# Two-layer graph network: degree-normalised convolution, then gated graph attention

A Trainium2 kernel in raw Bass, and a series of changes to it. Each change is traced through the code, then its result is given.

For 4096 nodes of 256 features, a first phase loads 32 row tiles of `x` and `adj`, keeps `x` times `W0` in `gst`, transposes the adjacency into bytes in `adjT`, and counts `deg`. Layer 0 accumulates the adjacency times `gst`, split into `ghi` and `glo`, in PSUM; `finish0` scales that sum by `dinv`, adds the node's own row times `kself`, bias, ReLU and residual, normalises the row and writes it to `x1p`, which is then stored to DRAM, as a high part and a remainder. Layer 1 runs 8 blocks of 32 steps: the scalar and vector engines build the weights `em`, split them into `ehi` and `elo`, and the tensor engine accumulates an attention sum and a plain neighbour sum, while the epilogue of the previous block is spread over the first 20 steps. Every engine has its own program, and counted semaphores order all accesses to the rings of two or four slots.

## The inputs

The reference program's inputs, by name, type and shape:

~~~text
x: float32 [4096, 256]
adj: float32 [4096, 4096]
L0_gnn_W: float32 [256, 256]
L0_gnn_b: float32 [256]
L1_gnn_W_sa: float32 [256, 256]
L1_gnn_a_sa: float32 [1, 512]
L1_gnn_W_gcnb: float32 [256, 256]
L1_gnn_b_gcnb: float32 [256]
L1_gnn_Wa: float32 [1, 512]
L1_gnn_ba: float32 [1]
L1_gnn_Wb: float32 [1, 512]
L1_gnn_bb: float32 [1]
~~~

## The kernel

This version passes the check below.

~~~python
from contextlib import ExitStack
import concourse.bass as bass
from concourse import mybir
ALU = mybir.AluOpType
ACT = mybir.ActivationFunctionType
F32 = mybir.dt.float32
F32R = mybir.dt.float32r
BF16 = mybir.dt.bfloat16
U8 = mybir.dt.uint8
P = 128
CHUNK = 512
TPB = CHUNK // P
EPS_NORM = 1e-5
EPS_SUM = 1e-5
SLOPE = 0.01
RAW_SLOTS = 4
XS_SLOTS = 4
EM_SLOTS = 4
EH_SLOTS = 4
AF_SLOTS = 4
EPI_FROM = 4
EPI_EVERY = 3
PEELED = 20
def two_layer_graph_kernel(nc, x, adj, W0, b0, Wsa, asa, Wg, bg, Wa, ba, Wb, bb, out):
    N, D = x.shape
    NT = N // P
    NB = N // CHUNK
    KC = D // P
    QB = NT // 4
    HALF = N // 2
    STEPS = NT
    x1_dram = nc.dram_tensor("x1_parts", [N, 2 * D], F32, kind="Internal").ap()
    sl_dram = nc.dram_tensor("s_left", [N, 1], F32, kind="Internal").ap()
    with ExitStack() as ctx:
        place = [(nc.sbuf_base + 31) // 32 * 32]
        def sb(name, shape, dt, at=None):
            size = 1
            for n in shape[1:]:
                size *= n
            size = (size * mybir.dt.size(dt) + 31) // 32 * 32
            if at is None:
                at = place[0]
                place[0] += size
            assert at + size <= nc.sbuf_usable_end, (name, at + size - nc.sbuf_usable_end)
            return nc.alloc_sbuf_tensor_at(name, shape, dt, offset=at), at, at + size
        def keep(name, shape, dt):
            return sb(name, shape, dt)[0]
        def sem(name):
            return ctx.enter_context(nc.semaphore(name))
        adjT, _, _ = sb("adjT", [P, NB, STEPS, CHUNK], U8)
        ident_b = keep("ident_b", [P, P], BF16)
        ident_f = keep("ident_f", [P, P], F32)
        ones_f = keep("ones_f", [P, P], F32)
        degh = keep("degh", [P, NT, 2], F32)
        deg = keep("deg", [P, NT], F32)
        dinv = keep("dinv", [P, NT], F32)
        kself = keep("kself", [P, NT], F32)
        dots = keep("dots", [P, NT, 4], F32)
        nsr = keep("nsr", [P, NT], F32)
        qsr = keep("qsr", [P, NT], F32)
        esl = keep("esl", [P, NT], F32)
        epsrow = keep("epsrow", [P, NT], F32)
        gatex = keep("gatex", [P, NT, 2], F32)
        consts = keep("consts", [P, 4], F32)
        gbias = keep("gbias", [P, 2], F32)
        stats = keep("stats", [P, 2, 6], F32)
        mv = keep("mv", [P, 2, 2], F32)
        vare = keep("vare", [P, 2], F32)
        rstd = keep("rstd", [P, 2], F32)
        lg = keep("lg", [P, 2, 2], F32)
        eg = keep("eg", [P, 2, 2], F32)
        gc = keep("gc", [P, 2, 2], F32)
        gr = keep("gr", [P, 2, 2], F32)
        den_sb = keep("den_sb", [P, TPB], F32)
        Wsa_sb = keep("Wsa_sb", [P, KC, D], F32)
        Wg_sb = keep("Wg_sb", [P, KC, D + 2], F32)
        bgB = keep("bgB", [P, D], F32)
        b0B = keep("b0B", [P, D], F32)
        VB = keep("VB", [P, 4, D], F32)
        base = place[0]
        gst, _, e_g = sb("gst", [P, NT, D], F32)
        ghi, _, _ = sb("ghi", [P, NT, D], F32R, at=base)
        raw, a_raw, _ = sb("raw", [P, RAW_SLOTS, HALF], F32)
        glo, _, _ = sb("glo", [P, NT, D], F32R, at=a_raw)
        W0_sb, a_w0, _ = sb("W0_sb", [P, KC, D], F32)
        xin, _, _ = sb("xin", [P, 2, D], F32)
        x1p, _, e1 = sb("x1p", [P, 2, 2 * D], F32R, at=a_w0)
        assert e1 <= place[0]
        xT, _, _ = sb("xT", [P, 2, D], F32)
        junk, a_junk, _ = sb("junk", [P, 2, HALF], U8)
        ghs, _, e1 = sb("ghs", [P, 2, D], F32R, at=a_junk)
        u, _, e1 = sb("u", [P, 2, D], F32, at=e1)
        assert e1 <= place[0]
        af0, a_af0, _ = sb("af0", [P, 2, CHUNK], F32R)
        aB, _, e1 = sb("aB", [P, 2, D], F32, at=a_af0)
        diag, _, e1 = sb("diag", [P, 4, P], F32, at=e1)
        assert e1 <= place[0]
        xres, _, _ = sb("xres", [P, 2, D], F32)
        djunk, _, _ = sb("djunk", [P, D], F32)
        place[0] = base
        xs, _, _ = sb("xs", [P, XS_SLOTS, 2 * D], F32R)
        af, _, _ = sb("af", [P, AF_SLOTS, CHUNK], F32R)
        e1x, _, _ = sb("e1x", [P, 2, CHUNK], F32)
        em, _, _ = sb("em", [P, EM_SLOTS, CHUNK], F32)
        ehi, _, _ = sb("ehi", [P, EH_SLOTS, CHUNK], F32R)
        elo, _, _ = sb("elo", [P, EH_SLOTS, CHUNK], F32R)
        slB, _, _ = sb("slB", [P, NB, CHUNK], F32)
        acc, _, _ = sb("acc", [P, CHUNK], F32)
        otA, _, _ = sb("otA", [P, KC, CHUNK], F32)
        otE, _, _ = sb("otE", [P, KC, CHUNK], F32)
        xe, _, _ = sb("xe", [P, 2, 2 * D], F32)
        w, _, _ = sb("w", [P, 2, D], F32)
        r, _, _ = sb("r", [P, 2, D], F32)
        res, _, _ = sb("res", [P, 2, D], F32)
        bank = [ctx.enter_context(nc.psum_tensor(f"bank{i}", [P, CHUNK], F32)) for i in range(8)]
        turned = [bank[q][:, :].bitcast(BF16).rearrange("p (j i) -> p j i", j=QB) for q in range(4)]
        xT_ps, xw_ps, prep_ps = bank[4], bank[5], bank[6]
        accA, accE = bank[0:2], bank[2:4]
        qE, qA = [bank[4], bank[6]], [bank[5], bank[7]]
        den_ps = bank[4]
        s_const = sem("s_const")
        s_past = sem("s_past")
        s_w = sem("s_w")
        s_w2 = sem("s_w2")
        s_prep = sem("s_prep")
        s_prep_pe = sem("s_prep_pe")
        s_raw = [sem(f"s_raw{i}") for i in range(RAW_SLOTS)]
        s_xin = [sem(f"s_xin{i}") for i in range(2)]
        s_xT = sem("s_xT")
        s_xTc = sem("s_xTc")
        s_xw = sem("s_xw")
        s_turn = [sem(f"s_turn{q}") for q in range(4)]
        s_at = [sem(f"s_at{q}") for q in range(4)]
        s_degh = sem("s_degh")
        s_deg = sem("s_deg")
        s_dinv = sem("s_dinv")
        s_kself = sem("s_kself")
        s_gst = sem("s_gst")
        s_ghs = sem("s_ghs")
        s_glo = sem("s_glo")
        s_ghi = sem("s_ghi")
        s_af0 = sem("s_af0")
        s_l0 = sem("s_l0")
        s_free0 = sem("s_free0")
        s_c0 = sem("s_c0")
        s_rstd0 = sem("s_rstd0")
        s_xres = [sem(f"s_xres{i}") for i in range(2)]
        s_x1 = sem("s_x1")
        s_dots = sem("s_dots")
        s_x1out = [sem(f"s_x1out{i}") for i in range(2)]
        s_slout = sem("s_slout")
        s_tab = sem("s_tab")
        s_tabe = sem("s_tabe")
        s_slB = sem("s_slB")
        s_xs = [sem(f"s_xs{i}") for i in range(XS_SLOTS)]
        s_af = sem("s_af")
        s_afu = sem("s_afu")
        s_e1 = sem("s_e1")
        s_em = sem("s_em")
        s_ehi = sem("s_ehi")
        s_elo = sem("s_elo")
        s_rs = sem("s_rs")
        s_step = sem("s_step")
        s_otA = sem("s_otA")
        s_otE = sem("s_otE")
        s_denp = sem("s_denp")
        s_den = sem("s_den")
        s_q = sem("s_q")
        s_qr = sem("s_qr")
        s_lg = sem("s_lg")
        s_eg = sem("s_eg")
        s_w1 = sem("s_w1")
        s_c1 = sem("s_c1")
        s_th = sem("s_th")
        s_mv = sem("s_mv")
        s_rstd1 = sem("s_rstd1")
        s_res = sem("s_res")
        s_xe = [sem(f"s_xe{i}") for i in range(2)]
        s_out = [sem(f"s_out{i}") for i in range(2)]
        def on_all(row):
            return row.broadcast_to([P, row.shape[-1]])
        def past(eng):
            eng.sem_inc(s_past, 1)
        block = ctx.enter_context(nc.Block())
        @block.sync
        def _(sp):
            def load_tile(ib, t, first):
                nt = ib * TPB + t
                if not (first and t < 2):
                    sp.wait_ge(s_xT, nt - 1)
                past(sp)
                sp.dma_start(xin[:, t % 2, :], x[bass.ds(nt * P, P), :]).then_inc(s_xin[t % 2], 16)
                for h in range(2):
                    slot = (2 * t + h) % RAW_SLOTS
                    if not (first and t < 2):
                        sp.wait_ge(s_turn[2 * h + 1], nt - 1)
                        past(sp)
                        sp.wait_ge(s_degh, 2 * nt + h - 3)
                    past(sp)
                    sp.dma_start(raw[:, slot, :], adj[bass.ds(nt * P, P), h * HALF:(h + 1) * HALF])\
                        .then_inc(s_raw[slot], 16)
            sp.dma_start(W0_sb[:, :, :], W0.rearrange("(c p) n -> p c n", p=P)).then_inc(s_w, 16)
            sp.dma_start(Wsa_sb[:, :, :], Wsa.rearrange("(c p) n -> p c n", p=P)).then_inc(s_w, 16)
            for a in range(2):
                sp.dma_start(aB[:, a, :], on_all(asa[:, a * D:(a + 1) * D])).then_inc(s_w, 16)
            for t in range(TPB):
                load_tile(0, t, True)
            for a, v in enumerate((Wa, Wb)):
                sp.dma_start(VB[:, 2 + a, :], on_all(v[:, D:2 * D])).then_inc(s_w2, 16)
                sp.dma_start(Wg_sb[:, :, D + a:D + a + 1],
                             v[0:1, 0:D].rearrange("o (c p) -> p c o", p=P),
                             allow_slow_non_contiguous=True).then_inc(s_w2, 16)
            sp.dma_start(Wg_sb[:, :, 0:D], Wg.rearrange("(c p) n -> p c n", p=P)).then_inc(s_w2, 16)
            sp.dma_start(b0B[:, :], on_all(b0.rearrange("(o n) -> o n", o=1))).then_inc(s_w2, 16)
            sp.dma_start(bgB[:, :], on_all(bg.rearrange("(o n) -> o n", o=1))).then_inc(s_w2, 16)
            for a, v in enumerate((ba, bb)):
                sp.dma_start(gbias[:, a:a + 1], on_all(v.rearrange("(o n) -> o n", o=1)))\
                    .then_inc(s_w2, 16)
            with sp.Fori(1, NB) as ib:
                for t in range(TPB):
                    load_tile(ib, t, False)
            def res_in(ib, t, first):
                nt = ib * TPB + t
                if not (first and t < 2):
                    sp.wait_ge(s_dots, nt - 1)
                past(sp)
                sp.dma_start(xres[:, t % 2, :], x[bass.ds(nt * P, P), :]).then_inc(s_xres[t % 2], 16)
            def x1_out(ib, t):
                nt = ib * TPB + t
                sp.wait_ge(s_x1, nt + 1)
                past(sp)
                sp.dma_start(x1_dram[bass.ds(nt * P, P), :], x1p[:, t % 2, :].bitcast(F32))\
                    .then_inc(s_x1out[t % 2], 16)
                sp.wait_ge(s_dots, nt + 1)
                past(sp)
                sp.dma_start(sl_dram[bass.ds(nt * P, P), :], dots[:, bass.ds(nt, 1), 0:1]
                             .rearrange("p a b -> p (a b)")).then_inc(s_slout, 16)
            for t in range(TPB):
                if t >= 2:
                    x1_out(0, t - 2)
                res_in(0, t, True)
            with sp.Fori(1, NB) as ib:
                for t in range(TPB):
                    x1_out(ib - 1 if t < 2 else ib, (t + 2) % TPB)
                    res_in(ib, t, False)
            for t in range(2, TPB):
                x1_out(NB - 1, t)
            for i in range(2):
                sp.wait_ge(s_x1out[i], 16 * NT // 2)
            sp.wait_ge(s_slout, 16 * NT)
            sp.wait_ge(s_tabe, 2)
            sp.wait_ge(s_tab, 4)
            def xs_in(n, jt, k, first):
                if not first:
                    sp.wait_ge(s_step, n - XS_SLOTS + 1)
                past(sp)
                sp.dma_start(xs[:, k % XS_SLOTS, :].bitcast(F32), x1_dram[bass.ds(jt * P, P), :])\
                    .then_inc(s_xs[k % XS_SLOTS], 16)
            def xe_in(ibp, t, first):
                nt = ibp * TPB + t
                if not (first and t < 2):
                    sp.wait_ge(s_mv, nt - 1)
                past(sp)
                sp.dma_start(xe[:, t % 2, :], x1_dram[bass.ds(nt * P, P), :]).then_inc(s_xe[t % 2], 16)
            def res_out(ibp, t):
                nt = ibp * TPB + t
                sp.wait_ge(s_res, nt + 1)
                past(sp)
                sp.dma_start(out[bass.ds(nt * P, P), :], res[:, t % 2, :]).then_inc(s_out[t % 2], 16)
            for k in range(XS_SLOTS):
                if k < 2:
                    sp.dma_start(slB[:, k, :], on_all(sl_dram[k * CHUNK:(k + 1) * CHUNK, :].rearrange("n o -> o n"))).then_inc(s_slB, 16)
                xs_in(k, k, k, True)
            for k in range(2, NB):
                sp.dma_start(slB[:, k, :], on_all(sl_dram[k * CHUNK:(k + 1) * CHUNK, :].rearrange("n o -> o n"))).then_inc(s_slB, 16)
            with sp.Fori(XS_SLOTS // XS_SLOTS, STEPS // XS_SLOTS) as four:
                jt = four * XS_SLOTS
                for k in range(XS_SLOTS):
                    xs_in(jt + k, jt + k, k, False)
            def block_streams(p, first):
                n0 = p * STEPS + STEPS
                for k in range(PEELED):
                    xs_in(n0 + k, k, k, False)
                    if k % EPI_EVERY == 0 and k // EPI_EVERY < TPB:
                        xe_in(p, k // EPI_EVERY, first)
                    if k >= EPI_FROM + 7 and (k - EPI_FROM - 7) % EPI_EVERY == 0 and (k - EPI_FROM - 7) // EPI_EVERY < TPB - 1:
                        res_out(p, (k - EPI_FROM - 7) // EPI_EVERY)
                with sp.Fori(PEELED // XS_SLOTS, STEPS // XS_SLOTS) as four:
                    jt = four * XS_SLOTS
                    for k in range(XS_SLOTS):
                        xs_in(n0 + jt + k, jt + k, k, False)
                res_out(p, TPB - 1)
            block_streams(0, True)
            with sp.Fori(1, NB - 1) as p:
                block_streams(p, False)
            for t in range(TPB):
                xe_in(NB - 1, t, False)
                if t > 0:
                    res_out(NB - 1, t - 1)
            res_out(NB - 1, TPB - 1)
            for i in range(2):
                sp.wait_ge(s_out[i], 16 * NT // 2)
        @block.gpsimd
        def _(pool):
            for tile in (ident_f, ident_b):
                pool.memset(tile[:, :], 0.0).then_inc(s_const, 1)
            pool.memset(ones_f[:, :], 1.0).then_inc(s_const, 1)
            for c, v in enumerate((-0.5, -1.0, EPS_NORM)):
                pool.memset(consts[:, c:c + 1], v).then_inc(s_const, 1)
            pool.wait_ge(s_const, 6)
            for tile in (ident_f, ident_b):
                pool.affine_select(out=tile[:, :], in_=tile[:, :], compare_op=ALU.not_equal, fill=1.0,
                                   base=0, pattern=[[-1, P]], channel_multiplier=1).then_inc(s_const, 1)
            with pool.Fori(0, NT) as nt:
                pool.wait_ge(s_deg, nt + 1)
                pool.tensor_tensor(dinv[:, bass.ds(nt, 1)], deg[:, bass.ds(nt, 1)], consts[:, 1:2], ALU.pow)\
                    .then_inc(s_dinv, 1)
            pool.wait_ge(s_dinv, NT)
            pool.tensor_tensor(kself[:, :], ones_f[:, 0:NT], dinv[:, :], ALU.add).then_inc(s_kself, 1)
            def norm_scale(i, seen, done, count):
                pool.wait_ge(seen, count + 1)
                pool.tensor_tensor(vare[:, i:i + 1], mv[:, i, 1:2], consts[:, 2:3], ALU.add).then_inc(done, 1)
                pool.wait_ge(done, 2 * count + 1)
                pool.tensor_tensor(rstd[:, i:i + 1], vare[:, i:i + 1], consts[:, 0:1], ALU.pow).then_inc(done, 1)
            with pool.Fori(0, NT // 2) as pair:
                nt = pair * 2
                for i in range(2):
                    pool.wait_ge(s_c0, TILE0 * (nt + i) + AGGR0)
                    pool.tensor_tensor(vare[:, i:i + 1], mv[:, i, 1:2], consts[:, 2:3], ALU.add)\
                        .then_inc(s_rstd0, 1)
                    pool.wait_ge(s_rstd0, 2 * (nt + i) + 1)
                    pool.tensor_tensor(rstd[:, i:i + 1], vare[:, i:i + 1], consts[:, 0:1], ALU.pow)\
                        .then_inc(s_rstd0, 1)
            def sum_first(n, ib_first, p):
                if not ib_first:
                    pool.wait_ge(s_denp, p + 1)
                pool.wait_ge(s_em, n + 1)
                if not ib_first:
                    pool.wait_ge(s_rs, n)
                past(pool)
                pool.tensor_copy(acc[:, :], em[:, 0, :]).then_inc(s_rs, 1)
            def sum_step(n, k):
                pool.wait_ge(s_em, n + 1)
                pool.wait_ge(s_rs, n)
                pool.tensor_tensor(acc[:, :], acc[:, :], em[:, k % EM_SLOTS, :], ALU.add).then_inc(s_rs, 1)
            sum_first(0, True, None)
            for k in range(1, EM_SLOTS):
                sum_step(k, k)
            with pool.Fori(EM_SLOTS // EM_SLOTS, STEPS // EM_SLOTS) as four:
                jt = four * EM_SLOTS
                for k in range(EM_SLOTS):
                    sum_step(jt + k, k)
            with pool.Fori(0, NB - 1) as p:
                n0 = p * STEPS + STEPS
                for k in range(PEELED):
                    if k == 0:
                        sum_first(n0, False, p)
                    else:
                        sum_step(n0 + k, k)
                    if k >= EPI_FROM + 3 and (k - EPI_FROM - 3) % EPI_EVERY == 0 and (k - EPI_FROM - 3) // EPI_EVERY < TPB:
                        t = (k - EPI_FROM - 3) // EPI_EVERY
                        norm_scale(t % 2, s_mv, s_rstd1, p * TPB + t)
                with pool.Fori(PEELED // EM_SLOTS, STEPS // EM_SLOTS) as four:
                    jt = four * EM_SLOTS
                    for k in range(EM_SLOTS):
                        sum_step(n0 + jt + k, k)
            for t in range(TPB):
                norm_scale(t % 2, s_mv, s_rstd1, (NB - 1) * TPB + t)
        @block.scalar
        def _(act):
            def load_tile(ib, t, first):
                nt = ib * TPB + t
                for h in range(2):
                    slot = (2 * t + h) % RAW_SLOTS
                    act.wait_ge(s_raw[slot], 32 * ib + 16 * (t // 2) + 16)
                    if not (first and t == 0):
                        act.wait_ge(s_degh, 2 * nt + h - 1)
                    past(act)
                    act.activation(junk[:, h, :], raw[:, slot, :], ACT.Copy,
                                   accum_out=degh[:, bass.ds(nt, 1), h:h + 1]).then_inc(s_degh, 1)
                    if h == 0:
                        act.wait_ge(s_xT, nt + 1)
                        if not (first and t < 2):
                            act.wait_ge(s_xw, nt - 1)
                        act.copy(xT[:, t % 2, :], xT_ps[:, 0:D]).then_inc(s_xTc, 1)
                act.wait_ge(s_turn[3], nt + 1)
                act.copy(adjT[:, bass.ds(ib, 1), 3 * QB:4 * QB, t * P:(t + 1) * P]
                         .rearrange("p a j i -> p (a j) i"), turned[3]).then_inc(s_at[3], 1)
            for t in range(TPB):
                load_tile(0, t, True)
            with act.Fori(1, NB) as ib:
                for t in range(TPB):
                    load_tile(ib, t, False)
            def g_high(jt):
                act.wait_ge(s_glo, jt + 1)
                act.copy(ghi[:, bass.ds(jt, 1), :], gst[:, bass.ds(jt, 1), :]).then_inc(s_ghi, 1)
            def chunk0(n, ib, jt, k, first):
                if not first:
                    act.wait_ge(s_l0, n - 1)
                act.copy(af0[:, k, :], adjT[:, bass.ds(ib, 1), bass.ds(jt, 1), :]
                         .rearrange("p a b i -> p (a b i)")).then_inc(s_af0, 1)
            act.wait_ge(s_gst, NT)
            for q in range(4):
                act.wait_ge(s_at[q], NT)
            for k in range(2):
                g_high(k)
                chunk0(k, 0, k, k, True)
            with act.Fori(2 // 2, STEPS // 2) as pair:
                jt = pair * 2
                for k in range(2):
                    g_high(jt + k)
                    chunk0(jt + k, 0, jt + k, k, False)
            with act.Fori(1, NB) as ib:
                with act.Fori(0, STEPS // 2) as pair:
                    jt = pair * 2
                    for k in range(2):
                        chunk0(ib * STEPS + jt + k, ib, jt + k, k, False)
            act.wait_ge(s_dots, NT)
            act.activation(qsr[:, :], dots[:, :, 1], ACT.Exp, scale=-SLOPE).then_inc(s_tabe, 1)
            act.activation(esl[:, :], dots[:, :, 0], ACT.Exp, scale=SLOPE).then_inc(s_tabe, 1)
            act.wait_ge(s_tab, 1)
            act.wait_ge(s_l0, NB * STEPS)
            for i in range(2):
                act.wait_ge(s_x1out[i], 16 * NT // 2)
            def step(n, ib, jt, k, first, last_high=True):
                if not first:
                    act.wait_ge(s_afu, n - AF_SLOTS + 1)
                chunk = adjT[:, bass.ds(ib, 1), bass.ds(jt, 1), :].rearrange("p a b i -> p (a b i)")
                act.copy(af[:, k % AF_SLOTS, :], chunk).then_inc(s_af, 1)
                act.activation(e1x[:, k % 2, :], slB[:, bass.ds(ib, 1), :].rearrange("p a i -> p (a i)"),
                               ACT.Exp, bias=nsr[:, bass.ds(jt, 1)], scale=SLOPE - 1.0).then_inc(s_e1, 1)
                if last_high:
                    high(n, k, first)
            def high(n, k, first):
                act.wait_ge(s_em, n)
                if not first:
                    act.wait_ge(s_step, n - EH_SLOTS + 1)
                act.copy(ehi[:, (k - 1) % EH_SLOTS, :], em[:, (k - 1) % EM_SLOTS, :]).then_inc(s_ehi, 1)
            act.wait_ge(s_slB, 16 * NB)
            for k in range(4):
                step(k, 0, k, k, True, last_high=k > 0)
            with act.Fori(4 // 4, STEPS // 4) as four:
                jt = four * 4
                for k in range(4):
                    step(jt + k, 0, jt + k, k, False)
            def copy_A(count):
                for c in range(KC):
                    if c == 0:
                        act.wait_ge(s_step, (count + 1) * STEPS)
                        if not isinstance(count, int) or count > 0:
                            act.wait_ge(s_q, count * TPB)
                    act.copy(otA[:, c, :], accA[c][:, :]).then_inc(s_otA, 1)
            def gates(nt, i):
                act.wait_ge(s_lg, nt + 1)
                act.activation(eg[:, i, :], lg[:, i, :], ACT.Exp, scale=-1.0).then_inc(s_eg, 1)
            def tanh(nt, i):
                act.wait_ge(s_w1, nt + 1)
                act.activation(w[:, i, :], w[:, i, :], ACT.Tanh, scale=0.5).then_inc(s_th, 1)
            with act.Fori(0, NB - 1) as p:
                n0 = p * STEPS + STEPS
                for k in range(PEELED):
                    step(n0 + k, p + 1, k, k, False)
                    if k == 1:
                        copy_A(p)
                    for t in range(TPB):
                        if k == EPI_FROM + EPI_EVERY * t + 1:
                            gates(p * TPB + t, t % 2)
                        if k == EPI_FROM + EPI_EVERY * t + 2:
                            tanh(p * TPB + t, t % 2)
                with act.Fori(PEELED // 4, STEPS // 4) as four:
                    jt = four * 4
                    for k in range(4):
                        step(n0 + jt + k, p + 1, jt + k, k, False)
            high(NB * STEPS, 0, False)
            copy_A(NB - 1)
            for t in range(TPB):
                gates((NB - 1) * TPB + t, t % 2)
                tanh((NB - 1) * TPB + t, t % 2)
        @block.vector
        def _(dve):
            dve.wait_ge(s_w, 64)
            for a in range(2):
                for c in range(KC):
                    if a + c > 0:
                        dve.wait_ge(s_prep, 2 * a + c)
                    dve.scalar_tensor_tensor(out=djunk[:, :], in0=Wsa_sb[:, c, :], scalar=1.0,
                                             in1=aB[:, a, :], op0=ALU.mult, op1=ALU.mult,
                                             accum_out=lg[:, a, c:c + 1]).then_inc(s_prep, 1)
            dve.wait_ge(s_prep, 4)
            dve.wait_ge(s_const, 8)
            for a in range(2):
                for c in range(KC):
                    dve.tensor_scalar(diag[:, 2 * a + c, :], ident_f[:, :], lg[:, a, c:c + 1], None, ALU.mult)\
                        .then_inc(s_prep, 1)
            dve.wait_ge(s_prep_pe, 1)
            dve.tensor_copy(VB[:, 0:2, :], prep_ps[:, :].rearrange("p (a n) -> p a n", a=2)).then_inc(s_prep, 1)
            def load_tile(ib, t, first):
                nt = ib * TPB + t
                for q in range(3):
                    dve.wait_ge(s_turn[q], nt + 1)
                    dve.tensor_copy(adjT[:, bass.ds(ib, 1), q * QB:(q + 1) * QB, t * P:(t + 1) * P]
                                    .rearrange("p a j i -> p (a j) i"), turned[q]).then_inc(s_at[q], 1)
                dve.wait_ge(s_degh, 2 * nt + 2)
                dve.tensor_scalar(deg[:, bass.ds(nt, 1)], degh[:, bass.ds(nt, 1), 0:1].rearrange("p a b -> p (a b)"),
                                  degh[:, bass.ds(nt, 1), 1:2].rearrange("p a b -> p (a b)"), 1.0,
                                  ALU.add, ALU.max).then_inc(s_deg, 1)
                dve.wait_ge(s_xw, nt + 1)
                dve.tensor_copy(gst[:, bass.ds(nt, 1), :].rearrange("p a n -> p (a n)"), xw_ps[:, 0:D]).then_inc(s_gst, 1)
            for t in range(TPB):
                load_tile(0, t, True)
            with dve.Fori(1, NB) as ib:
                for t in range(TPB):
                    load_tile(ib, t, False)
            dve.wait_ge(s_gst, NT)
            dve.wait_ge(s_turn[3], NT)
            def g_parts(jt, k, first):
                if not first:
                    dve.wait_ge(s_glo, jt - 1)
                dve.tensor_copy(ghs[:, k:k + 1, :], gst[:, bass.ds(jt, 1), :]).then_inc(s_ghs, 1)
                dve.wait_ge(s_ghs, jt + 1)
                dve.tensor_tensor(glo[:, bass.ds(jt, 1), :], gst[:, bass.ds(jt, 1), :],
                                  ghs[:, k:k + 1, :].bitcast(F32), ALU.subtract).then_inc(s_glo, 1)
            for k in range(2):
                g_parts(k, k, True)
            with dve.Fori(2 // 2, NT // 2) as pair:
                jt = pair * 2
                for k in range(2):
                    g_parts(jt + k, k, False)
            dve.wait_ge(s_w2, 16 * 9)
            dve.wait_ge(s_kself, 1)
            dve.wait_ge(s_dinv, NT)
            dve.wait_ge(s_ghi, NT)
            dve.wait_ge(s_glo, NT)
            dve.wait_ge(s_prep, 9)
            def finish0(ib, b, t, first):
                nt = ib * TPB + t
                ui, di, ki = u[:, t % 2, :], dinv[:, bass.ds(nt, 1)], kself[:, bass.ds(nt, 1)]
                c = [nt * TILE0]
                def link(ins):
                    ins.then_inc(s_c0, 1)
                    c[0] = c[0] + 1
                    dve.wait_ge(s_c0, c[0])
                if not (first and t < 2):
                    dve.wait_ge(s_x1, nt - 1)
                    dve.wait_ge(s_dots, nt - 1)
                dve.wait_ge(s_l0, ib * STEPS + STEPS)
                link(dve.tensor_scalar(ui, bank[b][:, D:2 * D], di, None, ALU.mult))
                dve.scalar_tensor_tensor(out=ui, in0=bank[b][:, 0:D], scalar=di, in1=ui, op0=ALU.mult,
                                         op1=ALU.add).then_inc(s_free0, 1)
                dve.wait_ge(s_free0, nt + 1)
                for part in (ghi, glo):
                    link(dve.scalar_tensor_tensor(
                        out=ui, in0=part[:, bass.ds(nt, 1), :].rearrange("p a n -> p (a n)").bitcast(F32),
                        scalar=ki, in1=ui, op0=ALU.mult, op1=ALU.add))
                link(dve.tensor_tensor(ui, ui, b0B[:, :], ALU.add))
                dve.wait_ge(s_xres[t % 2], 32 * ib + 16 * (t // 2) + 16)
                link(dve.scalar_tensor_tensor(out=ui, in0=ui, scalar=0.0, in1=xres[:, t % 2, :],
                                              op0=ALU.max, op1=ALU.add))
                link(dve.bn_stats(stats[:, t % 2, :], ui))
                past(dve)
                link(dve.bn_aggr(mv[:, t % 2, :], stats[:, t % 2, :]))
                dve.wait_ge(s_rstd0, 2 * nt + 2)
                link(dve.tensor_scalar(ui, ui, mv[:, t % 2, 0:1], rstd[:, t % 2:t % 2 + 1], ALU.subtract, ALU.mult))
                if not (first and t < 2):
                    dve.wait_ge(s_x1out[t % 2], 32 * ib + 16 * (t // 2))
                link(dve.tensor_copy(x1p[:, t % 2, 0:D], ui))
                dve.tensor_tensor(x1p[:, t % 2, D:2 * D], ui, x1p[:, t % 2, 0:D].bitcast(F32), ALU.subtract)\
                    .then_inc(s_x1, 1)
                if not (first and t == 0):
                    dve.wait_ge(s_dots, nt)
                for v in range(4):
                    ins = dve.scalar_tensor_tensor(
                        out=djunk[:, :], in0=ui, scalar=1.0, in1=VB[:, v, :], op0=ALU.mult, op1=ALU.mult,
                        accum_out=dots[:, bass.ds(nt, 1), v:v + 1].rearrange("p a b -> p (a b)"))
                    if v < 3:
                        link(ins)
                ins.then_inc(s_dots, 1)
            for ib in range(2):
                for t in range(TPB):
                    finish0(ib, (ib % 2) * TPB + t, t, ib == 0)
            with dve.Fori(2 // 2, NB // 2) as pair:
                ib2 = pair * 2
                for par in range(2):
                    for t in range(TPB):
                        finish0(ib2 + par, par * TPB + t, t, False)
            dve.wait_ge(s_dots, NT)
            dve.tensor_scalar(nsr[:, :], dots[:, :, 1], -1.0, None, ALU.mult).then_inc(s_tab, 1)
            for a in range(2):
                dve.tensor_scalar(gatex[:, :, a], dots[:, :, 2 + a], gbias[:, a:a + 1], None, ALU.add)\
                    .then_inc(s_tab, 1)
            dve.wait_ge(s_tabe, 2)
            dve.tensor_scalar(epsrow[:, :], esl[:, :], EPS_SUM, None, ALU.mult).then_inc(s_tab, 1)
            dve.wait_ge(s_tab, 4)
            for i in range(2):
                dve.wait_ge(s_x1out[i], 16 * NT // 2)
            def step(n, ib, jt, k, first):
                dve.wait_ge(s_e1, n + 1)
                if not first:
                    dve.wait_ge(s_elo, n - EM_SLOTS + 1)
                    dve.wait_ge(s_rs, n - EM_SLOTS + 1)
                chunk = adjT[:, bass.ds(ib, 1), bass.ds(jt, 1), :].rearrange("p a b i -> p (a b i)")
                dve.scalar_tensor_tensor(out=em[:, k % EM_SLOTS, :], in0=e1x[:, k % 2, :],
                                         scalar=qsr[:, bass.ds(jt, 1)], in1=chunk,
                                         op0=ALU.min, op1=ALU.mult).then_inc(s_em, 1)
                if not (first and k == 0):
                    low(n, k, first)
            def low(n, k, first):
                dve.wait_ge(s_ehi, n)
                if not first:
                    dve.wait_ge(s_step, n - EH_SLOTS + 1)
                dve.tensor_tensor(elo[:, (k - 1) % EH_SLOTS, :], em[:, (k - 1) % EM_SLOTS, :],
                                  ehi[:, (k - 1) % EH_SLOTS, :].bitcast(F32), ALU.subtract).then_inc(s_elo, 1)
            def copy_E(count):
                dve.wait_ge(s_step, (count + 1) * STEPS)
                if not isinstance(count, int) or count > 0:
                    dve.wait_ge(s_q, count * TPB)
                for c in range(KC):
                    dve.tensor_copy(otE[:, c, :], accE[c][:, :]).then_inc(s_otE, 1)
            def sums(count):
                dve.wait_ge(s_denp, count + 1)
                if not isinstance(count, int) or count > 0:
                    dve.wait_ge(s_w1, count * TPB)
                dve.tensor_tensor(den_sb[:, :], den_ps[:, D + 4:D + 4 + TPB],
                                  epsrow[:, bass.ds(count * TPB, TPB)], ALU.add).then_inc(s_den, 1)
            def logits(nt, i):
                dve.wait_ge(s_q, nt + 1)
                dve.tensor_tensor(lg[:, i, :], qA[i][:, D:D + 2],
                                  gatex[:, bass.ds(nt, 1), :].rearrange("p a b -> p (a b)"), ALU.add)\
                    .then_inc(s_lg, 1)
            def gated_sum(p, nt, t):
                i, c = t % 2, [nt * TILE1]
                def link(ins):
                    ins.then_inc(s_c1, 1)
                    c[0] = c[0] + 1
                    dve.wait_ge(s_c1, c[0])
                dve.wait_ge(s_eg, nt + 1)
                dve.wait_ge(s_den, p + 1)
                link(dve.tensor_scalar(gc[:, i, :], eg[:, i, :], 1.0, None, ALU.add))
                link(dve.tensor_tensor(gc[:, i, 0:1], gc[:, i, 0:1], den_sb[:, t:t + 1], ALU.mult))
                link(dve.reciprocal(gr[:, i, :], gc[:, i, :]))
                link(dve.tensor_scalar(w[:, i, :], qE[i][:, 0:D], gr[:, i, 0:1], None, ALU.mult))
                dve.scalar_tensor_tensor(out=w[:, i, :], in0=qA[i][:, 0:D], scalar=gr[:, i, 1:2],
                                         in1=w[:, i, :], op0=ALU.mult, op1=ALU.add).then_inc(s_qr, 1)
                dve.wait_ge(s_qr, nt + 1)
                dve.scalar_tensor_tensor(out=w[:, i, :], in0=bgB[:, :], scalar=gr[:, i, 1:2],
                                         in1=w[:, i, :], op0=ALU.mult, op1=ALU.add).then_inc(s_w1, 1)
            def residual(p, nt, t):
                i, c = t % 2, [nt * TILE1 + 4]
                def link(ins):
                    ins.then_inc(s_c1, 1)
                    c[0] = c[0] + 1
                    dve.wait_ge(s_c1, c[0])
                dve.wait_ge(s_th, nt + 1)
                dve.wait_ge(s_xe[i], 32 * p + 16 * (t // 2) + 16)
                link(dve.scalar_tensor_tensor(out=r[:, i, :], in0=w[:, i, :], scalar=0.5, in1=xe[:, i, 0:D],
                                              op0=ALU.mult, op1=ALU.add))
                link(dve.scalar_tensor_tensor(out=r[:, i, :], in0=xe[:, i, D:2 * D], scalar=0.5, in1=r[:, i, :],
                                              op0=ALU.add, op1=ALU.add))
                link(dve.bn_stats(stats[:, i, :], r[:, i, :]))
                past(dve)
                dve.bn_aggr(mv[:, i, :], stats[:, i, :]).then_inc(s_mv, 1)
            def normalise(p, nt, t, first):
                i = t % 2
                dve.wait_ge(s_rstd1, 2 * nt + 2)
                if not (first and t < 2):
                    dve.wait_ge(s_out[i], 32 * p + 16 * (t // 2))
                dve.tensor_scalar(res[:, i, :], r[:, i, :], mv[:, i, 0:1], rstd[:, i:i + 1],
                                  ALU.subtract, ALU.mult).then_inc(s_res, 1)
            for k in range(4):
                step(k, 0, k, k, True)
            with dve.Fori(4 // 4, STEPS // 4) as four:
                jt = four * 4
                for k in range(4):
                    step(jt + k, 0, jt + k, k, False)
            def block_steps(p, first):
                n0 = p * STEPS + STEPS
                for k in range(PEELED):
                    step(n0 + k, p + 1, k, k, False)
                    if k == 1:
                        copy_E(p)
                    if k == 3:
                        sums(p)
                    for t in range(TPB):
                        nt, s = p * TPB + t, EPI_FROM + EPI_EVERY * t
                        if k == s:
                            logits(nt, t % 2)
                        if k == s + 1:
                            gated_sum(p, nt, t)
                        if k == s + 3:
                            residual(p, nt, t)
                        if k == s + 5:
                            normalise(p, nt, t, first)
                with dve.Fori(PEELED // 4, STEPS // 4) as four:
                    jt = four * 4
                    for k in range(4):
                        step(n0 + jt + k, p + 1, jt + k, k, False)
            block_steps(0, True)
            with dve.Fori(1, NB - 1) as p:
                block_steps(p, False)
            low(NB * STEPS, 0, False)
            copy_E(NB - 1)
            sums(NB - 1)
            for t in range(TPB):
                nt = (NB - 1) * TPB + t
                logits(nt, t % 2)
                gated_sum(NB - 1, nt, t)
                residual(NB - 1, nt, t)
                normalise(NB - 1, nt, t, False)
        @block.tensor
        def _(pe):
            pe.wait_ge(s_const, 8)
            pe.wait_ge(s_prep, 8)
            for v in range(4):
                ins = pe.matmul(prep_ps[:, v * P:(v + 1) * P], ones_f[:, :], diag[:, v, :], start=True, stop=True)
            ins.then_inc(s_prep_pe, 1)
            def load_tile(ib, t, first):
                nt = ib * TPB + t
                pe.wait_ge(s_xin[t % 2], 32 * ib + 16 * (t // 2) + 16)
                if not (first and t == 0):
                    pe.wait_ge(s_xTc, nt)
                for c in range(KC):
                    ins = pe.transpose(xT_ps[:, c * P:(c + 1) * P], xin[:, t % 2, c * P:(c + 1) * P], ident_f[:, :])
                ins.then_inc(s_xT, 1)
                for h in range(2):
                    slot = (2 * t + h) % RAW_SLOTS
                    bits = raw[:, slot, :].bitcast(BF16).rearrange("p (n two) -> p n two", two=2)
                    pe.wait_ge(s_raw[slot], 32 * ib + 16 * (t // 2) + 16)
                    for q in (2 * h, 2 * h + 1):
                        if not (first and t == 0):
                            pe.wait_ge(s_at[q], nt)
                        for j in range(QB):
                            col = ((q % 2) * QB + j) * P
                            ins = pe.transpose(turned[q][:, j, :], bits[:, col:col + P, 1], ident_b[:, :])
                        ins.then_inc(s_turn[q], 1)
                    if h == 0:
                        pe.wait_ge(s_xTc, nt + 1)
                        if not (first and t == 0):
                            pe.wait_ge(s_gst, nt)
                        for c in range(KC):
                            ins = pe.matmul(xw_ps[:, 0:D], xT[:, t % 2, c * P:(c + 1) * P], W0_sb[:, c, :],
                                            start=(c == 0), stop=(c == KC - 1))
                        ins.then_inc(s_xw, 1)
            for t in range(TPB):
                load_tile(0, t, True)
            with pe.Fori(1, NB) as ib:
                for t in range(TPB):
                    load_tile(ib, t, False)
            def step0(n, par, jt, k, start, stop, parts):
                pe.wait_ge(s_af0, n + 1)
                if parts:
                    pe.wait_ge(s_ghi, jt + 1)
                    pe.wait_ge(s_glo, jt + 1)
                for t in range(TPB):
                    b = bank[par * TPB + t][:, :]
                    for c, part in enumerate((ghi, glo)):
                        ins = pe.matmul(b[:, c * D:(c + 1) * D], af0[:, k, t * P:(t + 1) * P],
                                        part[:, bass.ds(jt, 1), :].rearrange("p a n -> p (a n)"),
                                        start=start and c == 0, stop=stop, skip_group_check=True)
                ins.then_inc(s_l0, 1)
            def block0(ib, par, parts, wait):
                if wait:
                    pe.wait_ge(s_free0, ib * TPB - TPB)
                n0 = ib * STEPS
                for k in range(2):
                    step0(n0 + k, par, k, k, k == 0, False, parts)
                with pe.Fori(2 // 2, (STEPS - 2) // 2) as pair:
                    jt = pair * 2
                    for k in range(2):
                        step0(n0 + jt + k, par, jt + k, k, False, False, parts)
                for k in range(2):
                    step0(n0 + STEPS - 2 + k, par, STEPS - 2 + k, k, False, k == 1, parts)
            pe.wait_ge(s_gst, NT)
            pe.wait_ge(s_at[3], NT)
            pe.wait_ge(s_prep, 9)
            block0(0, 0, True, False)
            block0(1, 1, False, False)
            with pe.Fori(2 // 2, NB // 2) as pair:
                ib2 = pair * 2
                for par in range(2):
                    block0(ib2 + par, par, False, True)
            def step(n, k, landed, start, stop, first, p):
                tile = xs[:, k % XS_SLOTS, :]
                hi = [tile[:, c * P:(c + 1) * P] for c in range(KC)]
                lo = [tile[:, D + c * P:D + (c + 1) * P] for c in range(KC)]
                pe.wait_ge(s_xs[k % XS_SLOTS], landed)
                pe.wait_ge(s_af, n + 1)
                a, eh, el = af[:, k % AF_SLOTS, :], ehi[:, k % EH_SLOTS, :], elo[:, k % EH_SLOTS, :]
                for c in range(KC):
                    if start and not first:
                        pe.wait_ge(s_otA, KC * p + c + 1)
                    pe.matmul(accA[c][:, :], hi[c], a, start=start, stop=False, skip_group_check=True)
                    ins = pe.matmul(accA[c][:, :], lo[c], a, start=False, stop=stop, skip_group_check=True)
                ins.then_inc(s_afu, 1)
                pe.wait_ge(s_ehi, n + 1)
                for c in range(KC):
                    if start and not first:
                        pe.wait_ge(s_otE, KC * p + c + 1)
                    pe.matmul(accE[c][:, :], hi[c], eh, start=start, stop=False, skip_group_check=True)
                    pe.matmul(accE[c][:, :], lo[c], eh, start=False, stop=False, skip_group_check=True)
                pe.wait_ge(s_elo, n + 1)
                for c in range(KC):
                    ins = pe.matmul(accE[c][:, :], hi[c], el, start=False, stop=stop, skip_group_check=True)
                ins.then_inc(s_step, 1)
            def row_sums(count):
                pe.wait_ge(s_rs, (count + 1) * STEPS)
                if isinstance(count, int) and count == 0:
                    pe.wait_ge(s_free0, NB * TPB)
                else:
                    pe.wait_ge(s_qr, count * TPB)
                for t in range(TPB):
                    ins = pe.matmul(den_ps[:, D + 4 + t:D + 5 + t], acc[:, t * P:(t + 1) * P], ones_f[:, 0:1],
                                    start=True, stop=True, skip_group_check=True)
                ins.then_inc(s_denp, 1)
            def weights(p, nt, t, first):
                i = t % 2
                if t == 0:
                    pe.wait_ge(s_otA, KC * p + KC)
                    pe.wait_ge(s_otE, KC * p + KC)
                    pe.wait_ge(s_den, p + 1)
                if not (first and t < 2):
                    pe.wait_ge(s_qr, nt - 1)
                for c in range(KC):
                    pe.matmul(qE[i][:, 0:D], otE[:, c, t * P:(t + 1) * P], Wsa_sb[:, c, :],
                              start=(c == 0), stop=(c == KC - 1), skip_group_check=True)
                for c in range(KC):
                    ins = pe.matmul(qA[i][:, 0:D + 2], otA[:, c, t * P:(t + 1) * P], Wg_sb[:, c, :],
                                    start=(c == 0), stop=(c == KC - 1), skip_group_check=True)
                ins.then_inc(s_q, 1)
            per = 16 * STEPS // XS_SLOTS
            pe.wait_ge(s_free0, NB * TPB)
            for k in range(4):
                step(k, k, 16, k == 0, False, True, None)
            with pe.Fori(4 // 4, (STEPS - 4) // 4) as four:
                jt = four * 4
                for k in range(4):
                    step(jt + k, k, 4 * jt + 16, False, False, True, None)
            for k in range(4):
                step(STEPS - 4 + k, k, per, False, k == 3, True, None)
            def block_steps(p, first):
                n0, c0 = p * STEPS + STEPS, p * per + per
                for k in range(PEELED):
                    step(n0 + k, k, c0 + 16 * (k // 4) + 16, k == 0, False, False, p)
                    if k == 1:
                        row_sums(p)
                    for t in range(TPB):
                        if k == EPI_FROM + EPI_EVERY * t - 1:
                            weights(p, p * TPB + t, t, first)
                with pe.Fori(PEELED // 4, (STEPS - 4) // 4) as four:
                    jt = four * 4
                    for k in range(4):
                        step(n0 + jt + k, k, c0 + 4 * jt + 16, False, False, False, p)
                for k in range(4):
                    step(n0 + STEPS - 4 + k, k, c0 + per, False, k == 3, False, p)
            block_steps(0, True)
            with pe.Fori(1, NB - 1) as p:
                block_steps(p, False)
            row_sums(NB - 1)
            for t in range(TPB):
                weights(NB - 1, (NB - 1) * TPB + t, t, False)
TILE0 = 12
AGGR0 = 7
TILE1 = 7
_INS = ['x', 'adj', 'L0_gnn_W', 'L0_gnn_b', 'L1_gnn_W_sa', 'L1_gnn_a_sa', 'L1_gnn_W_gcnb', 'L1_gnn_b_gcnb',
        'L1_gnn_Wa', 'L1_gnn_ba', 'L1_gnn_Wb', 'L1_gnn_bb']
_OUTS = [((4096, 256), 'float32')]
def kernel(**inputs):
    import numpy as _np
    import concourse.bacc as _bacc
    from concourse import mybir as _mybir
    from concourse.bass_utils import run_bass_kernel_spmd as _run
    nc = _bacc.Bacc("TRN2", target_bir_lowering=False, num_devices=1, dynamic_dma_scratch_size=1024)
    arrays, args = {}, []
    for name in _INS:
        a = _np.ascontiguousarray(inputs[name])
        arrays[f"in_{name}_dram"] = a
        args.append(nc.dram_tensor(f"in_{name}_dram", a.shape, _mybir.dt.from_np(a.dtype), kind="ExternalInput").ap())
    for i, (shape, dtype) in enumerate(_OUTS):
        dt = _mybir.dt.from_np(_np.dtype(dtype))
        args.append(nc.dram_tensor(f"out_{i}_dram", shape, dt, kind="ExternalOutput").ap())
    two_layer_graph_kernel(nc, *args)
    r = _run(nc, [arrays], core_ids=[0])
    got = tuple(r.results[0][f"out_{i}_dram"] for i in range(len(_OUTS)))
    return got[0]
~~~

## The check

Each version is built for the chip and then run in the instruction-level simulator with its race detector on. The run must end, and the outputs must be finite and agree with the reference within bounds. A version can fail by a data race (a PSUM bank conflict among them), a semaphore race, a deadlock, NaN or inf, wrong values, a read of memory that it has not written, or a refusal by the build. The simulator fills memory that was never written with NaN and refuses most reads of bytes that still belong to an earlier tile.

## Change 1, to the kernel above

~~~diff
--- before.py
+++ after.py
@@ -54,6 +54,7 @@
         degh = keep("degh", [P, NT, 2], F32)
         deg = keep("deg", [P, NT], F32)
         dinv = keep("dinv", [P, NT], F32)
+        droot = keep("droot", [P, NT], F32)
         kself = keep("kself", [P, NT], F32)
         dots = keep("dots", [P, NT, 4], F32)
         nsr = keep("nsr", [P, NT], F32)
@@ -305,7 +306,7 @@
             for tile in (ident_f, ident_b):
                 pool.memset(tile[:, :], 0.0).then_inc(s_const, 1)
             pool.memset(ones_f[:, :], 1.0).then_inc(s_const, 1)
-            for c, v in enumerate((-0.5, -1.0, EPS_NORM)):
+            for c, v in enumerate((-0.5, 0.5, EPS_NORM)):
                 pool.memset(consts[:, c:c + 1], v).then_inc(s_const, 1)
             pool.wait_ge(s_const, 6)
             for tile in (ident_f, ident_b):
@@ -313,10 +314,13 @@
                                    base=0, pattern=[[-1, P]], channel_multiplier=1).then_inc(s_const, 1)
             with pool.Fori(0, NT) as nt:
                 pool.wait_ge(s_deg, nt + 1)
-                pool.tensor_tensor(dinv[:, bass.ds(nt, 1)], deg[:, bass.ds(nt, 1)], consts[:, 1:2], ALU.pow)\
+                pool.tensor_tensor(dinv[:, bass.ds(nt, 1)], deg[:, bass.ds(nt, 1)], consts[:, 0:1], ALU.pow)\
                     .then_inc(s_dinv, 1)
+            pool.tensor_tensor(droot[:, :], deg[:, :], consts[:, 1:2].broadcast_to([P, NT]), ALU.pow)\
+                .then_inc(s_kself, 1)
             pool.wait_ge(s_dinv, NT)
-            pool.tensor_tensor(kself[:, :], ones_f[:, 0:NT], dinv[:, :], ALU.add).then_inc(s_kself, 1)
+            pool.wait_ge(s_kself, 1)
+            pool.tensor_tensor(kself[:, :], droot[:, :], dinv[:, :], ALU.add).then_inc(s_kself, 1)
             def norm_scale(i, seen, done, count):
                 pool.wait_ge(seen, count + 1)
                 pool.tensor_tensor(vare[:, i:i + 1], mv[:, i, 1:2], consts[:, 2:3], ALU.add).then_inc(done, 1)
@@ -434,7 +438,7 @@
             def high(n, k, first):
                 act.wait_ge(s_em, n)
                 if not first:
-                    act.wait_ge(s_step, n - EH_SLOTS + 1)
+                    act.wait_ge(s_step, n - EH_SLOTS)
                 act.copy(ehi[:, (k - 1) % EH_SLOTS, :], em[:, (k - 1) % EM_SLOTS, :]).then_inc(s_ehi, 1)
             act.wait_ge(s_slB, 16 * NB)
             for k in range(4):
@@ -504,8 +508,10 @@
                 dve.tensor_scalar(deg[:, bass.ds(nt, 1)], degh[:, bass.ds(nt, 1), 0:1].rearrange("p a b -> p (a b)"),
                                   degh[:, bass.ds(nt, 1), 1:2].rearrange("p a b -> p (a b)"), 1.0,
                                   ALU.add, ALU.max).then_inc(s_deg, 1)
+                dve.wait_ge(s_dinv, nt + 1)
                 dve.wait_ge(s_xw, nt + 1)
-                dve.tensor_copy(gst[:, bass.ds(nt, 1), :].rearrange("p a n -> p (a n)"), xw_ps[:, 0:D]).then_inc(s_gst, 1)
+                dve.tensor_scalar(gst[:, bass.ds(nt, 1), :].rearrange("p a n -> p (a n)"), xw_ps[:, 0:D],
+                                  dinv[:, bass.ds(nt, 1)], None, ALU.mult).then_inc(s_gst, 1)
             for t in range(TPB):
                 load_tile(0, t, True)
             with dve.Fori(1, NB) as ib:
@@ -527,8 +533,7 @@
                 for k in range(2):
                     g_parts(jt + k, k, False)
             dve.wait_ge(s_w2, 16 * 9)
-            dve.wait_ge(s_kself, 1)
-            dve.wait_ge(s_dinv, NT)
+            dve.wait_ge(s_kself, 2)
             dve.wait_ge(s_ghi, NT)
             dve.wait_ge(s_glo, NT)
             dve.wait_ge(s_prep, 9)
@@ -607,7 +612,7 @@
             def low(n, k, first):
                 dve.wait_ge(s_ehi, n)
                 if not first:
-                    dve.wait_ge(s_step, n - EH_SLOTS + 1)
+                    dve.wait_ge(s_step, n - EH_SLOTS)
                 dve.tensor_tensor(elo[:, (k - 1) % EH_SLOTS, :], em[:, (k - 1) % EM_SLOTS, :],
                                   ehi[:, (k - 1) % EH_SLOTS, :].bitcast(F32), ALU.subtract).then_inc(s_elo, 1)
             def copy_E(count):
~~~

The change gives `dinv` exponent -0.5, adds `droot` with exponent 0.5, builds `kself` from both, scales `gst` by `dinv`, and lowers the `s_step` thresholds in `high` and `low` by one. Two things are to be checked: whether `gst`, `dinv` and `kself` together give the layer-0 sum the reference expects, and whether each `ehi` and `elo` slot is overwritten only after its last matmul read.

`finish0` forms `bank[b]` times `di` plus the node's own `ghi` and `glo` times `ki`. In the passing kernel `gst` is plain xw, `dinv` is 1/deg and `kself` is 1 + 1/deg, so neighbour j enters row i with a_ij/deg_i.

Here `gst` row j is xw_j·deg_j^-0.5, `dinv` is deg^-0.5 and `kself` is deg^0.5 + deg^-0.5. The own term is (deg^0.5 + deg^-0.5)·deg^-0.5 = 1 + 1/deg, unchanged. The neighbour weight becomes a_ij·deg_i^-0.5·deg_j^-0.5. With deg_i = 16 and deg_j = 9 that is 1/12 where 1/16 is required. The factor sqrt(deg_i/deg_j) differs from neighbour to neighbour, so the row normalisation through `mv` and `rstd` cannot cancel it.

The slots hold. `high` and `low` at n fill the slot of step n-1, last read by step n-5. `s_step` reaches n-4 on that step's last matmul, and the Trainium skill's TensorE page has matmuls complete in program order. Layer 0 computes another normalisation, and the output is wrong.

Verdict: it gives wrong values.

Result: the version gave wrong values.

~~~text
output 0 (4096, 256): relative error 4.050e-02 (under 2e-2 is asked for); farthest at (2895, 130): 1.4452905654907227 for 2.1260879039764404
~~~

## Change 2, to the kernel above

~~~diff
--- before.py
+++ after.py
@@ -54,6 +54,7 @@
         degh = keep("degh", [P, NT, 2], F32)
         deg = keep("deg", [P, NT], F32)
         dinv = keep("dinv", [P, NT], F32)
+        droot = keep("droot", [P, NT], F32)
         kself = keep("kself", [P, NT], F32)
         dots = keep("dots", [P, NT, 4], F32)
         nsr = keep("nsr", [P, NT], F32)
@@ -194,7 +195,6 @@
                     slot = (2 * t + h) % RAW_SLOTS
                     if not (first and t < 2):
                         sp.wait_ge(s_turn[2 * h + 1], nt - 1)
-                        past(sp)
                         sp.wait_ge(s_degh, 2 * nt + h - 3)
                     past(sp)
                     sp.dma_start(raw[:, slot, :], adj[bass.ds(nt * P, P), h * HALF:(h + 1) * HALF])\
@@ -305,7 +305,7 @@
             for tile in (ident_f, ident_b):
                 pool.memset(tile[:, :], 0.0).then_inc(s_const, 1)
             pool.memset(ones_f[:, :], 1.0).then_inc(s_const, 1)
-            for c, v in enumerate((-0.5, -1.0, EPS_NORM)):
+            for c, v in enumerate((-0.5, 0.5, EPS_NORM)):
                 pool.memset(consts[:, c:c + 1], v).then_inc(s_const, 1)
             pool.wait_ge(s_const, 6)
             for tile in (ident_f, ident_b):
@@ -313,10 +313,13 @@
                                    base=0, pattern=[[-1, P]], channel_multiplier=1).then_inc(s_const, 1)
             with pool.Fori(0, NT) as nt:
                 pool.wait_ge(s_deg, nt + 1)
-                pool.tensor_tensor(dinv[:, bass.ds(nt, 1)], deg[:, bass.ds(nt, 1)], consts[:, 1:2], ALU.pow)\
+                pool.tensor_tensor(dinv[:, bass.ds(nt, 1)], deg[:, bass.ds(nt, 1)], consts[:, 0:1], ALU.pow)\
                     .then_inc(s_dinv, 1)
+            pool.tensor_tensor(droot[:, :], deg[:, :], consts[:, 1:2].broadcast_to([P, NT]), ALU.pow)\
+                .then_inc(s_kself, 1)
             pool.wait_ge(s_dinv, NT)
-            pool.tensor_tensor(kself[:, :], ones_f[:, 0:NT], dinv[:, :], ALU.add).then_inc(s_kself, 1)
+            pool.wait_ge(s_kself, 1)
+            pool.tensor_tensor(kself[:, :], droot[:, :], dinv[:, :], ALU.add).then_inc(s_kself, 1)
             def norm_scale(i, seen, done, count):
                 pool.wait_ge(seen, count + 1)
                 pool.tensor_tensor(vare[:, i:i + 1], mv[:, i, 1:2], consts[:, 2:3], ALU.add).then_inc(done, 1)
@@ -434,7 +437,7 @@
             def high(n, k, first):
                 act.wait_ge(s_em, n)
                 if not first:
-                    act.wait_ge(s_step, n - EH_SLOTS + 1)
+                    act.wait_ge(s_step, n - EH_SLOTS)
                 act.copy(ehi[:, (k - 1) % EH_SLOTS, :], em[:, (k - 1) % EM_SLOTS, :]).then_inc(s_ehi, 1)
             act.wait_ge(s_slB, 16 * NB)
             for k in range(4):
@@ -527,8 +530,7 @@
                 for k in range(2):
                     g_parts(jt + k, k, False)
             dve.wait_ge(s_w2, 16 * 9)
-            dve.wait_ge(s_kself, 1)
-            dve.wait_ge(s_dinv, NT)
+            dve.wait_ge(s_kself, 2)
             dve.wait_ge(s_ghi, NT)
             dve.wait_ge(s_glo, NT)
             dve.wait_ge(s_prep, 9)
@@ -607,7 +609,7 @@
             def low(n, k, first):
                 dve.wait_ge(s_ehi, n)
                 if not first:
-                    dve.wait_ge(s_step, n - EH_SLOTS + 1)
+                    dve.wait_ge(s_step, n - EH_SLOTS)
                 dve.tensor_tensor(elo[:, (k - 1) % EH_SLOTS, :], em[:, (k - 1) % EM_SLOTS, :],
                                   ehi[:, (k - 1) % EH_SLOTS, :].bitcast(F32), ALU.subtract).then_inc(s_elo, 1)
             def copy_E(count):
~~~

The change takes `dinv` and a new `droot` from powers -0.5 and 0.5, sums them into `kself`, drops one `past(sp)`, and lowers the `s_step` thresholds in `high` and `low` by one. Two things are to be checked: whether `ehi` and `elo` slots are free when rewritten, and whether `dinv` and `kself` are the factors `finish0` must apply to the `gst` this version stores.

`high` and `low` at n write slot `(k - 1) % EH_SLOTS` for step n-1. With four slots its previous content belonged to step n-5. PE increments `s_step` once per step, on the last `accE` matmul with `el`, and matmuls finish in program order. After step n-5 the count is n-4, which is exactly `n - EH_SLOTS`. The slots are free when rewritten. The dropped `past(sp)` leaves both waits on `s_turn` and `s_degh` ahead of the DMA.

`load_tile` still stores `gst` by `dve.tensor_copy` from `xw_ps`, so `gst` is plain xw. `dinv` is now deg^-0.5, `droot` is deg^0.5, and `kself` is deg^0.5 + deg^-0.5. `finish0` then yields S·deg^-0.5 + xw·(deg^0.5 + deg^-0.5), with S the neighbour sum. The passing kernel yields S/deg + xw·(1 + 1/deg). The new sum is the old one times sqrt(deg): fourfold for a row of degree 16. `b0B` and `xres` are then added unscaled, so the row normalisation cannot divide the factor out, and layer 0 is wrong.

Verdict: it gives wrong values.

Result: the version gave wrong values.

~~~text
output 0 (4096, 256): relative error 5.046e-01 (under 2e-2 is asked for); farthest at (1033, 102): 5.053818225860596 for 1.6212900876998901
~~~

## Change 3, to the kernel above

~~~diff
--- before.py
+++ after.py
@@ -54,6 +54,7 @@
         degh = keep("degh", [P, NT, 2], F32)
         deg = keep("deg", [P, NT], F32)
         dinv = keep("dinv", [P, NT], F32)
+        droot = keep("droot", [P, NT], F32)
         kself = keep("kself", [P, NT], F32)
         dots = keep("dots", [P, NT, 4], F32)
         nsr = keep("nsr", [P, NT], F32)
@@ -313,10 +314,13 @@
                                    base=0, pattern=[[-1, P]], channel_multiplier=1).then_inc(s_const, 1)
             with pool.Fori(0, NT) as nt:
                 pool.wait_ge(s_deg, nt + 1)
-                pool.tensor_tensor(dinv[:, bass.ds(nt, 1)], deg[:, bass.ds(nt, 1)], consts[:, 1:2], ALU.pow)\
+                pool.tensor_tensor(dinv[:, bass.ds(nt, 1)], deg[:, bass.ds(nt, 1)], consts[:, 0:1], ALU.pow)\
                     .then_inc(s_dinv, 1)
+            pool.tensor_tensor(droot[:, :], deg[:, :], consts[:, 1:2].broadcast_to([P, NT]), ALU.pow)\
+                .then_inc(s_kself, 1)
             pool.wait_ge(s_dinv, NT)
-            pool.tensor_tensor(kself[:, :], ones_f[:, 0:NT], dinv[:, :], ALU.add).then_inc(s_kself, 1)
+            pool.wait_ge(s_kself, 1)
+            pool.tensor_tensor(kself[:, :], droot[:, :], dinv[:, :], ALU.add).then_inc(s_kself, 1)
             def norm_scale(i, seen, done, count):
                 pool.wait_ge(seen, count + 1)
                 pool.tensor_tensor(vare[:, i:i + 1], mv[:, i, 1:2], consts[:, 2:3], ALU.add).then_inc(done, 1)
@@ -434,7 +438,7 @@
             def high(n, k, first):
                 act.wait_ge(s_em, n)
                 if not first:
-                    act.wait_ge(s_step, n - EH_SLOTS + 1)
+                    act.wait_ge(s_step, n - EH_SLOTS)
                 act.copy(ehi[:, (k - 1) % EH_SLOTS, :], em[:, (k - 1) % EM_SLOTS, :]).then_inc(s_ehi, 1)
             act.wait_ge(s_slB, 16 * NB)
             for k in range(4):
@@ -527,8 +531,7 @@
                 for k in range(2):
                     g_parts(jt + k, k, False)
             dve.wait_ge(s_w2, 16 * 9)
-            dve.wait_ge(s_kself, 1)
-            dve.wait_ge(s_dinv, NT)
+            dve.wait_ge(s_kself, 2)
             dve.wait_ge(s_ghi, NT)
             dve.wait_ge(s_glo, NT)
             dve.wait_ge(s_prep, 9)
@@ -607,7 +610,7 @@
             def low(n, k, first):
                 dve.wait_ge(s_ehi, n)
                 if not first:
-                    dve.wait_ge(s_step, n - EH_SLOTS + 1)
+                    dve.wait_ge(s_step, n - EH_SLOTS)
                 dve.tensor_tensor(elo[:, (k - 1) % EH_SLOTS, :], em[:, (k - 1) % EM_SLOTS, :],
                                   ehi[:, (k - 1) % EH_SLOTS, :].bitcast(F32), ALU.subtract).then_inc(s_elo, 1)
             def copy_E(count):
~~~

The change computes `dinv` with `consts[:, 0:1]` and a new `droot` with `consts[:, 1:2]`, adds them into `kself`, and lowers the `s_step` thresholds in `high` and `low` by one. Two things are to be checked: whether the exponents in `consts` yield the `dinv` and `kself` that `finish0` needs, and whether the matmuls have finished with each `ehi` and `elo` slot before it is rewritten.

`consts` is still filled from `(-0.5, -1.0, EPS_NORM)`. The new lines read `consts[:, 0:1]` for `dinv`, giving deg^-0.5, and `consts[:, 1:2]` for `droot`, giving deg^-1 rather than a square root. `kself` is therefore deg^-1 + deg^-0.5, while `gst` remains the plain copy of `xw_ps`.

`finish0` multiplies the neighbour sum by `di` and the own row by `ki`. The passing kernel's factors are 1/deg and 1 + 1/deg. For a row of degree 16 they are 0.0625 and 1.0625; here they are 0.25 and 0.3125. The neighbours weigh four times too much and the own row less than a third of its share, so the proportion between them is changed before bias, ReLU and residual. No row scaling restores that, and `x1p` is wrong.

The slots hold: `high` and `low` at n rewrite what step n-5 read, and `s_step` equals n-4, the new threshold, once that step's last matmul is done. The wrong factors alone put the output off.

Verdict: it gives wrong values.

Result: the version gave wrong values.

~~~text
output 0 (4096, 256): relative error 4.039e-01 (under 2e-2 is asked for); farthest at (3018, 120): 2.306135416030884 for -0.8983853459358215
~~~

## Change 4, to the kernel above

~~~diff
--- before.py
+++ after.py
@@ -194,7 +194,6 @@
                     slot = (2 * t + h) % RAW_SLOTS
                     if not (first and t < 2):
                         sp.wait_ge(s_turn[2 * h + 1], nt - 1)
-                        past(sp)
                         sp.wait_ge(s_degh, 2 * nt + h - 3)
                     past(sp)
                     sp.dma_start(raw[:, slot, :], adj[bass.ds(nt * P, P), h * HALF:(h + 1) * HALF])\
@@ -434,7 +433,7 @@
             def high(n, k, first):
                 act.wait_ge(s_em, n)
                 if not first:
-                    act.wait_ge(s_step, n - EH_SLOTS + 1)
+                    act.wait_ge(s_step, n - EH_SLOTS)
                 act.copy(ehi[:, (k - 1) % EH_SLOTS, :], em[:, (k - 1) % EM_SLOTS, :]).then_inc(s_ehi, 1)
             act.wait_ge(s_slB, 16 * NB)
             for k in range(4):
@@ -607,7 +606,7 @@
             def low(n, k, first):
                 dve.wait_ge(s_ehi, n)
                 if not first:
-                    dve.wait_ge(s_step, n - EH_SLOTS + 1)
+                    dve.wait_ge(s_step, n - EH_SLOTS)
                 dve.tensor_tensor(elo[:, (k - 1) % EH_SLOTS, :], em[:, (k - 1) % EM_SLOTS, :],
                                   ehi[:, (k - 1) % EH_SLOTS, :].bitcast(F32), ALU.subtract).then_inc(s_elo, 1)
             def copy_E(count):
~~~

The change removes the `past(sp)` between the `s_turn` and `s_degh` waits in the load of `raw`, and lowers the `s_step` thresholds in `high` and `low` by one. Two things are to be checked: whether both waits still hold back the DMA into a reused `raw` slot, and whether each `ehi` and `elo` slot is rewritten only after the step that last read it.

A reused `raw` slot was last filled for half h of tile nt-2. Its readers are the PE transposes into `turned[2h]` and `turned[2h+1]`, and the scalar engine's `act.activation(junk[:, h, :], ...)`. The first are counted by `s_turn[2 * h + 1]`, which is nt-1 after tile nt-2; the second is increment 2(nt-2)+h+1 = 2nt+h-3 of `s_degh`. Both waits remain, with these counts, ahead of `past(sp)` and the `dma_start`. The Trainium skill's DMA page puts semaphore waits on the issuing sequencer before dispatch, so the load leaves only after both; the removed line only added to `s_past`.

`high` and `low` at n fill the slot of step n-1 in a ring of four, so the last reader is step n-5. PE adds one to `s_step` on the final `accE` matmul of each step, which reads `el`; the earlier ones read `eh` or `el`. By the skill's TensorE page matmuls complete in program order, so count n-4 covers every read by step n-5. The vector engine's own read of `ehi`, in `low` at n-4, is covered too, because the `el` matmuls of step n-5 wait for `s_elo` at n-4. The threshold `n - EH_SLOTS` is n-4. Each slot is rewritten after its last read.

Verdict: it passes the check.

Result: the version passed the check.

## Change 5, on top of change 4

~~~diff
--- before.py
+++ after.py
@@ -180,7 +180,7 @@
         def on_all(row):
             return row.broadcast_to([P, row.shape[-1]])
         def past(eng):
-            eng.sem_inc(s_past, 1)
+            eng.wait_ge(s_const, 8)
         block = ctx.enter_context(nc.Block())
         @block.sync
         def _(sp):
@@ -304,7 +304,7 @@
             for tile in (ident_f, ident_b):
                 pool.memset(tile[:, :], 0.0).then_inc(s_const, 1)
             pool.memset(ones_f[:, :], 1.0).then_inc(s_const, 1)
-            for c, v in enumerate((-0.5, -1.0, EPS_NORM)):
+            for c, v in enumerate((-0.5, 0.5, EPS_NORM)):
                 pool.memset(consts[:, c:c + 1], v).then_inc(s_const, 1)
             pool.wait_ge(s_const, 6)
             for tile in (ident_f, ident_b):
~~~

The change makes `past` wait for `s_const` to reach 8 instead of incrementing `s_past`, and sets the second column of `consts` to 0.5 instead of -1.0. Two things are to be checked: whether every `past` call can complete and keeps the order its caller relies on, and whether each reader of `consts[:, 1:2]` gets the exponent its result requires.

`s_const` receives six increments from the memsets of `ident_f`, `ident_b`, `ones_f` and three columns of `consts`, and two from `affine_select`. That makes 8, and the pool issues all of them at the start of its program, with `pool.wait_ge(s_const, 6)` as the only wait among them and ahead of its own first `past`. Every `past` call is therefore met. The waits that stand before `past` in `load_tile`, `sum_first` or `finish0` keep their places and counts, so the callers' order holds.

`consts[:, 1:2]` has one reader, the `ALU.pow` that writes `dinv`, and the column now holds 0.5. `dinv` becomes deg^0.5 where the version it starts from has 1/deg. `kself` is `ones_f` plus `dinv`, hence 1 + deg^0.5 instead of 1 + 1/deg.

`finish0` uses `di` on the neighbour sum in `bank[b]` and `ki` on the own row. For a degree of 16 the factors are 4 and 5, where 0.0625 and 1.0625 are required. The neighbours are weighted 64 times too high, the own row under five times, and layer 0 delivers wrong rows.

Verdict: it gives wrong values.

Result: the version gave wrong values.

~~~text
output 0 (4096, 256): relative error 9.190e-01 (under 2e-2 is asked for); farthest at (3582, 51): 3.4353928565979004 for -2.44419002532959
~~~

## Change 6, on top of change 4

~~~diff
--- before.py
+++ after.py
@@ -194,6 +194,7 @@
                     slot = (2 * t + h) % RAW_SLOTS
                     if not (first and t < 2):
                         sp.wait_ge(s_turn[2 * h + 1], nt - 1)
+                        past(sp)
                         sp.wait_ge(s_degh, 2 * nt + h - 3)
                     past(sp)
                     sp.dma_start(raw[:, slot, :], adj[bass.ds(nt * P, P), h * HALF:(h + 1) * HALF])\
@@ -426,6 +427,9 @@
                     act.wait_ge(s_afu, n - AF_SLOTS + 1)
                 chunk = adjT[:, bass.ds(ib, 1), bass.ds(jt, 1), :].rearrange("p a b i -> p (a b i)")
                 act.copy(af[:, k % AF_SLOTS, :], chunk).then_inc(s_af, 1)
+                if not (first and k < 2):
+                    act.wait_ge(s_em, n - 1)
+                past(act)
                 act.activation(e1x[:, k % 2, :], slB[:, bass.ds(ib, 1), :].rearrange("p a i -> p (a i)"),
                                ACT.Exp, bias=nsr[:, bass.ds(jt, 1)], scale=SLOPE - 1.0).then_inc(s_e1, 1)
                 if last_high:
~~~

The change restores `past(sp)` between the `s_turn` and `s_degh` waits, and adds a wait for `s_em` at `n - 1` and a `past(act)` before the activation that writes `e1x`. Two things are to be checked: whether `s_em` can reach that count without the `e1x` chunk still to be written, and whether each `e1x` slot has been read before its next write.

`s_em` is incremented once per step by the vector engine's `scalar_tensor_tensor` into `em`, so count n-1 means that steps 0 to n-2 are done. The scalar engine's preceding step n-1 ended with `high(n - 1, ...)`, whose first line waits for `s_em` to reach that same n-1. The added wait at step n therefore asks for a count already seen: step 2 asks for 1, which step 1's `high` awaited. Steps 0 and 1 skip it through `first and k < 2`. The chunk of step n is not needed for it, so no circle arises.

The `e1x` ring has two slots, and step n writes `e1x[:, k % 2, :]`. Its previous content came from step n-2, and its only reader is the vector engine's `em` instruction of step n-2, which carries the increment to n-1. After the wait that read is finished; step n-1 uses the other slot.

`past(act)` and the restored `past(sp)` only add to `s_past`. The waits on `s_turn` and `s_degh` still both precede the load of `raw`.

Verdict: it passes the check.

Result: the version passed the check.
